# A change to a kernel

A Trainium2 kernel in Tile. Each change is traced through the code before it is run; then its result is given, and at the end why.

## The inputs

The reference program's inputs, by name, type and shape:

~~~text
x: float32 [16, 256, 256]
ctx_1024: float32 [16, 77, 256]
L0_attn_w_qkv: float32 [768, 256]
L0_attn_w_out: float32 [256, 256]
L0_attn_b_out: float32 [256]
L0_xattn_Wq: float32 [256, 256]
L0_xattn_bq: float32 [256]
L0_xattn_Wk: float32 [256, 256]
L0_xattn_bk: float32 [256]
L0_xattn_Wv: float32 [256, 256]
L0_xattn_bv: float32 [256]
L0_ffn_ln1_weight: float32 [256]
L0_ffn_ln1_bias: float32 [256]
L0_ffn_ln2_weight: float32 [256]
L0_ffn_ln2_bias: float32 [256]
L0_ffn_qkv_weight: float32 [384, 256]
L0_ffn_proj_weight: float32 [256, 256]
L0_ffn_router_weight: float32 [8, 256]
L0_ffn_moe_w1: float32 [8, 256, 512]
L0_ffn_moe_w2: float32 [8, 512, 256]
~~~

## The kernel

This version passes the check below.

~~~python
from contextlib import ExitStack
import concourse.bass as bass
import concourse.tile as tile
from concourse import mybir
from concourse.ap import dram_disjoint_views
from concourse.masks import make_identity
from concourse._compat import with_exitstack
FP = mybir.dt.float32
AF = mybir.ActivationFunctionType
ALU = mybir.AluOpType
AX = mybir.AxisListType
PSUM = bass.MemoryType.PSUM
P = 128
S = 16
N = 256
D = 256
NT = N // P
NC = D // P
H = 16
HD = D // H
G = 4
R = H // G
CTX = 77
NE = 8
FF = 512
NF = FF // P
HH = 8
KVW = P + HH
EPS = 1e-5
TURNS = (12, 4)
STEP = 2
DT = STEP * NT
BULK = 400
START_LAG = 2
END_LAG = 3
WE = NC * FF + NF * D
FP_I = mybir.dt.int32
def picks(n, d):
    def until(d):
        pairs = 2 * N * STEP * (d + 1)
        if d == n // STEP - 1:
            return (pairs + NE * (P - 1)) // P
        return max(0, -(-(pairs - NE * (P - 1)) // P))
    return until(d) - (until(d - 1) if d else 0)
@with_exitstack
def decoder_kernel(
    ctx: ExitStack,
    tc: tile.TileContext,
    x: bass.AP,
    ctxT: bass.AP,
    w_qkvT: bass.AP,
    w_outT: bass.AP,
    wqT: bass.AP,
    wkT: bass.AP,
    wvT: bass.AP,
    w_qkv3T: bass.AP,
    w_projT: bass.AP,
    w_routerT: bass.AP,
    cols: bass.AP,
    rows: bass.AP,
    w1: bass.AP,
    w2: bass.AP,
    out: bass.AP,
):
    nc = tc.nc
    const = ctx.enter_context(tc.tile_pool(name="const", bufs=1))
    io = ctx.enter_context(tc.tile_pool(name="io", bufs=2))
    one = ctx.enter_context(tc.tile_pool(name="one", bufs=1))
    two = ctx.enter_context(tc.tile_pool(name="two", bufs=2))
    small = ctx.enter_context(tc.tile_pool(name="small", bufs=3))
    hpool = ctx.enter_context(tc.tile_pool(name="hpool", bufs=2))
    ps_a = ctx.enter_context(tc.tile_pool(name="ps_a", bufs=2, space=PSUM))
    ps_k = ctx.enter_context(tc.tile_pool(name="ps_k", bufs=1, space=PSUM))
    ps_b = ctx.enter_context(tc.tile_pool(name="ps_b", bufs=1, space=PSUM))
    ps_e = ctx.enter_context(tc.tile_pool(name="ps_e", bufs=4, space=PSUM))
    def chunked(src, width, name):
        t = const.tile([P, src.shape[0] // P, width], FP, name=name)
        nc.sync.dma_start(out=t, in_=src.rearrange("(c p) o -> p c o", p=P))
        return t
    def load_x(b):
        t = io.tile([P, NT, D], FP, tag="xb", name=f"xb_{b}")
        nc.sync.dma_start(out=t, in_=x[b].rearrange("(t p) d -> p t d", p=P))
        return t
    def load_context(b0):
        t = two.tile([P, NC, 2 * CTX], FP, tag="ct", name=f"ct_{b0}")
        nc.sync.dma_start(
            out=t, in_=ctxT[:, b0 * CTX : (b0 + 2) * CTX].rearrange("(c p) n -> p c n", p=P)
        )
        return t
    x_next = [load_x(0)]
    wqkv_sb = chunked(w_qkvT, 3 * D, "wqkv_sb")
    rows_sb = const.tile([P, 2, D], FP, name="rows_sb")
    nc.sync.dma_start(out=rows_sb, in_=rows.partition_broadcast(P))
    wout_sb = chunked(w_outT, D, "wout_sb")
    cols_sb = const.tile([P, 6, NC], FP, name="cols_sb")
    nc.sync.dma_start(out=cols_sb, in_=cols)
    ct_next = [load_context(0)]
    wk_sb = chunked(wkT, D, "wk_sb")
    wv_sb = chunked(wvT, D, "wv_sb")
    wq_sb = chunked(wqT, D, "wq_sb")
    x_next.append(load_x(1))
    wqkv3_sb = chunked(w_qkv3T, D + 2 * G * HD, "wqkv3_sb")
    wproj_sb = chunked(w_projT, D, "wproj_sb")
    wr_sb = chunked(w_routerT, NE, "wr_sb")
    we_sb = const.tile([P, NE * WE], FP, name="we_sb")
    for e in range(NE):
        lo = e * WE
        nc.sync.dma_start(
            out=we_sb[:, lo : lo + NC * FF].rearrange("p (c f) -> p c f", c=NC),
            in_=w1[e].rearrange("(c p) f -> p c f", p=P),
        )
        nc.sync.dma_start(
            out=we_sb[:, lo + NC * FF : lo + WE].rearrange("p (c d) -> p c d", c=NF),
            in_=w2[e].rearrange("(c p) d -> p c d", p=P),
        )
    b_out, bv = rows_sb[:, 0, :], rows_sb[:, 1, :]
    bq, bk, ln1_w, ln1_b, ln2_w, ln2_b = (cols_sb[:, i, :] for i in range(6))
    ident = const.tile([P, P], FP, name="ident")
    make_identity(nc, ident)
    neg_half = const.tile([P, 4], FP, name="neg_half")
    nc.gpsimd.memset(neg_half, -0.5)
    bd = const.tile([P, KVW], FP, name="bd")
    nc.gpsimd.memset(bd, 1.0)
    for lo, width, pat in ((0, P, [[-HD, HH], [0, HD]]), (P, HH, [[-HD, HH]])):
        v = bd[:, lo : lo + width]
        if len(pat) == 2:
            v = v.rearrange("p (h m) -> p h m", m=HD)
        nc.gpsimd.affine_select(
            out=v, in_=v, pattern=pat, compare_op=ALU.is_ge, fill=0.0, base=0, channel_multiplier=1
        )
        nc.gpsimd.affine_select(
            out=v,
            in_=v,
            pattern=[[-s, n] for s, n in pat],
            compare_op=ALU.is_ge,
            fill=0.0,
            base=HD - 1,
            channel_multiplier=-1,
        )
    before = const.tile([P, NE, NE], FP, name="before")
    nc.gpsimd.memset(before, 1.0)
    nc.gpsimd.affine_select(
        out=before,
        in_=before,
        pattern=[[1, NE], [-1, NE]],
        compare_op=ALU.is_gt,
        fill=0.0,
        base=0,
        channel_multiplier=0,
    )
    earlier = const.tile([P, P], FP, name="earlier")
    ones = const.tile([P, P], FP, name="ones")
    nc.gpsimd.memset(ones, 1.0)
    nc.gpsimd.affine_select(
        out=earlier, in_=ones, pattern=[[1, P]], compare_op=ALU.is_gt, fill=0.0, base=0, channel_multiplier=-1
    )
    n_picks = max(picks(n, d) for n in TURNS for d in range(n // STEP))
    count_i = const.tile([P, max(n_picks, NE)], FP_I, name="count_i")
    nc.gpsimd.iota(count_i, pattern=[[1, max(n_picks, NE)]], base=0, channel_multiplier=0)
    count = const.tile([P, max(n_picks, NE)], FP, name="count")
    nc.vector.tensor_copy(count, count_i)
    region, slots_in, slots_out, scatters, first_slot, pad_slot = [], [], [], [], [], []
    for u, n in enumerate(TURNS):
        blocks = n * N // P + 1
        region.append(blocks)
        shape = [(NE * blocks + 2) * P, D]
        slots_in.append(tc.dram_tile(shape, FP, name=f"slots_in_{u}"))
        slots_out.append(tc.dram_tile(shape, FP, name=f"slots_out_{u}"))
        scatters.append(dram_disjoint_views(slots_in[u], 2 * NT * n + NE))
        for lst, rise in ((first_slot, 0), (pad_slot, 1)):
            ti = const.tile([P, NE], FP_I, name=f"slot_i_{u}_{rise}")
            nc.gpsimd.iota(ti, pattern=[[blocks * P, NE]], base=0, channel_multiplier=rise)
            tf = const.tile([P, NE], FP, name=f"slot_f_{u}_{rise}")
            nc.vector.tensor_copy(tf, ti)
            lst.append(tf)
    residual = tc.dram_tile([S, N, D], FP, name="residual")
    def clear_slots(x1):
        zeros = hpool.tile([P, FF], FP, tag="h", name="zeros")
        nc.vector.tensor_scalar(zeros, x1.rearrange("p t d -> p (t d)"), 0.0, None, ALU.mult)
        for u, blocks in enumerate(region):
            stand_in = slots_in[u][NE * blocks * P :, :].rearrange("(p r) d -> p (r d)", p=P)
            nc.scalar.dma_start(out=stand_in, in_=zeros)
            rows_of = slots_out[u].rearrange("(p r) d -> p (r d)", p=P)
            rows_of = rows_of.rearrange("p (k m) -> p k m", m=FF)
            k = rows_of.shape[1]
            nc.scalar.dma_start(out=rows_of, in_=zeros.unsqueeze(1).to_broadcast([P, k, FF]))
    at_all = const.tile([P, S * NT, 2], FP_I, name="at_all")
    ws_all = const.tile([P, S * NT, NE], FP, name="ws_all")
    v1 = const.tile([P, NT, NC, KVW], FP, name="v1")
    nc.gpsimd.memset(v1[:, :, :, P:], 1.0)
    k_all = const.tile([P, NT, G, S, HD], FP, name="k_all")
    v_all = const.tile([P, NT, G, HD, S], FP, name="v_all")
    def transposed(ps, src, name):
        pt = ps.tile([P, NC, N], FP, tag="pm", name=f"pt_{name}")
        for c in range(NC):
            for t in range(NT):
                nc.tensor.transpose(pt[:, c, bass.ts(t, P)], src[:, t, bass.ts(c, P)], ident)
        return pt
    def transposed_sb(ps, src, name):
        pt = transposed(ps, src, name)
        t = one.tile([P, NC, N], FP, tag="tTb" if ps is ps_b else "tTa", name=f"tT_{name}")
        nc.scalar.copy(t, pt)
        return t
    def project(dst, lhsT, rhs):
        for c in range(NC):
            nc.tensor.matmul(dst, lhsT=lhsT(c), rhs=rhs(c), start=(c == 0), stop=(c == NC - 1))
    def normalized(dst, src, nt, name):
        st = small.tile([P, 4, 6], FP, tag="bn_st", name=f"st_{name}")
        mv = small.tile([P, 4, 2], FP, tag="bn_mv", name=f"mv_{name}")
        for t in range(nt):
            nc.vector.bn_stats(st[:, t, :], src[:, t, :])
            nc.vector.bn_aggr(mv[:, t, :], st[:, t, :])
        rstd = small.tile([P, 4], FP, tag="rstd", name=f"rstd_{name}")
        nc.gpsimd.tensor_scalar(rstd[:, :nt], mv[:, :nt, 1], EPS, None, ALU.add)
        nc.gpsimd.tensor_tensor(rstd[:, :nt], rstd[:, :nt], neg_half[:, :nt], ALU.pow)
        shift = small.tile([P, 4], FP, tag="shift", name=f"shift_{name}")
        nc.vector.scalar_tensor_tensor(
            shift[:, :nt], mv[:, :nt, 0], -1.0, rstd[:, :nt], ALU.mult, ALU.mult
        )
        for t in range(nt):
            nc.scalar.activation(
                dst[:, t, :],
                src[:, t, :],
                AF.Identity,
                bias=shift[:, t : t + 1],
                scale=rstd[:, t : t + 1],
            )
    def elu_plus_one(dst, src, name):
        e = two.tile([P, N * NC], FP, tag="elu", name=f"elu_{name}")
        e = e[:, : src.free_size()]
        if len(src.shape) == 3:
            e = e.rearrange("p (a b) -> p a b", b=src.shape[2])
        nc.scalar.activation(e, src, AF.Relu, scale=-1.0)
        nc.scalar.activation(e, e, AF.Exp, scale=-1.0)
        nc.vector.scalar_tensor_tensor(dst, src, 0.0, e, ALU.max, ALU.add)
    def linear_attention(b, xb):
        xT = transposed_sb(ps_a, xb, f"x_{b}")
        pq = ps_a.tile([P, NC, N], FP, tag="pm", name=f"pq_{b}")
        for j in range(NC):
            project(pq[:, j, :], lambda c: wqkv_sb[:, c, bass.ts(j, P)], lambda c: xT[:, c, :])
        q = one.tile([P, NC, N], FP, tag="q1", name=f"q1_{b}")
        elu_plus_one(q, pq, f"q_{b}")
        k = one.tile([P, NT, D], FP, tag="k1", name=f"k1_{b}")
        v = v1
        for t in range(NT):
            pkv = ps_a.tile([P, 2 * D], FP, tag="pm", name=f"pkv_{b}_{t}")
            project(pkv, lambda c: xT[:, c, bass.ts(t, P)], lambda c: wqkv_sb[:, c, D:])
            elu_plus_one(k[:, t, :], pkv[:, :D], f"k_{b}_{t}")
            nc.scalar.copy(v[:, t, :, :P], pkv[:, D:].rearrange("p (j m) -> p j m", m=P))
        pkv = ps_a.tile([P, NC, KVW], FP, tag="pm", name=f"pks_{b}")
        for j in range(NC):
            for t in range(NT):
                nc.tensor.matmul(
                    pkv[:, j, :],
                    lhsT=k[:, t, bass.ts(j, P)],
                    rhs=v[:, t, j, :],
                    start=(t == 0),
                    stop=(t == NT - 1),
                )
        kv = one.tile([P, NC, KVW], FP, tag="kv", name=f"kv_{b}")
        nc.vector.tensor_tensor(kv, pkv, bd.unsqueeze(1).to_broadcast([P, NC, KVW]), ALU.mult)
        attn = one.tile([P, NT, D], FP, tag="attna", name=f"attn_{b}")
        for t in range(NT):
            pn = ps_a.tile([P, NC, KVW], FP, tag="pm", name=f"pn_{b}_{t}")
            for j in range(NC):
                nc.tensor.matmul(
                    pn[:, j, :], lhsT=q[:, j, bass.ts(t, P)], rhs=kv[:, j, :], start=True, stop=True
                )
            z = small.tile([P, NC, HH], FP, tag="z", name=f"z_{b}_{t}")
            nc.vector.tensor_scalar(z, pn[:, :, P:], 1e-6, None, ALU.add)
            nc.vector.reciprocal(z, z)
            nc.vector.tensor_tensor(
                attn[:, t, :].rearrange("p (j h m) -> p j h m", j=NC, m=HD),
                pn[:, :, :P].rearrange("p j (h m) -> p j h m", m=HD),
                z.unsqueeze(3).to_broadcast([P, NC, HH, HD]),
                ALU.mult,
            )
        yield
        aT = transposed_sb(ps_a, attn, f"a1_{b}")
        po = ps_a.tile([P, NT, D], FP, tag="pm", name=f"po1_{b}")
        for t in range(NT):
            project(po[:, t, :], lambda c: aT[:, c, bass.ts(t, P)], lambda c: wout_sb[:, c, :])
        y = one.tile([P, NT, D], FP, tag="x1", name=f"x1_{b}")
        nc.gpsimd.tensor_tensor(y, xb, b_out.unsqueeze(1).to_broadcast([P, NT, D]), ALU.add)
        nc.vector.tensor_tensor(y, po, y, ALU.add)
        normalized(y, y, NT, f"n1_{b}")
        return y
    def context_keys(b0, ct):
        pk = ps_a.tile([P, NC, 2 * CTX], FP, tag="pm", name=f"pk_{b0}")
        kT = two.tile([P, NC, 2 * CTX], FP, tag="kT", name=f"kT_{b0}")
        for j in range(NC):
            project(pk[:, j, :], lambda c: wk_sb[:, c, bass.ts(j, P)], lambda c: ct[:, c, :])
        for j in range(NC):
            nc.vector.tensor_scalar(kT[:, j, :], pk[:, j, :], bk[:, j : j + 1], None, ALU.add)
        return kT
    def cross_attention(b, x1, ct, kT):
        own = bass.ts(b % 2, CTX)
        pv = ps_a.tile([P, D], FP, tag="pm", name=f"pv_{b}")
        project(pv[:CTX, :], lambda c: ct[:, c, own], lambda c: wv_sb[:, c, :])
        v = one.tile([P, D], FP, tag="v2", name=f"v2_{b}")
        nc.vector.tensor_tensor(v[:CTX, :], pv[:CTX, :], bv[:CTX, :], ALU.add)
        xT = transposed_sb(ps_a, x1, f"x1_{b}")
        pq = ps_a.tile([P, NC, N], FP, tag="pm", name=f"pq2_{b}")
        for j in range(NC):
            project(pq[:, j, :], lambda c: wq_sb[:, c, bass.ts(j, P)], lambda c: xT[:, c, :])
        q = one.tile([P, NC, N], FP, tag="q2", name=f"q2_{b}")
        for j in range(NC):
            nc.scalar.activation(q[:, j, :], pq[:, j, :], AF.Identity, bias=bq[:, j : j + 1])
        psc = ps_a.tile([P, NT, CTX], FP, tag="pm", name=f"psc_{b}")
        for t in range(NT):
            project(psc[:, t, :], lambda c: q[:, c, bass.ts(t, P)], lambda c: kT[:, c, own])
        nmax = small.tile([P, NT], FP, tag="nmax", name=f"nmax_{b}")
        nc.vector.tensor_reduce(nmax, psc, AX.X, ALU.max, negate=True)
        p = one.tile([P, NT, CTX], FP, tag="p2", name=f"p2_{b}")
        total = small.tile([P, NT], FP, tag="total", name=f"total_{b}")
        for t in range(NT):
            nc.scalar.activation(
                p[:, t, :],
                psc[:, t, :],
                AF.Exp,
                bias=nmax[:, t : t + 1],
                accum_out=total[:, t : t + 1],
            )
        nc.vector.reciprocal(total, total)
        yield
        pt = ps_a.tile([P, NT, P], FP, tag="pm", name=f"ptp_{b}")
        for t in range(NT):
            nc.tensor.transpose(pt[:CTX, t, :], p[:, t, :], ident)
        pT = one.tile([P, NT, P], FP, tag="pT", name=f"pT_{b}")
        nc.scalar.copy(pT[:CTX], pt[:CTX])
        pa = ps_a.tile([P, NT, D], FP, tag="pm", name=f"pa_{b}")
        for t in range(NT):
            nc.tensor.matmul(pa[:, t, :], lhsT=pT[:CTX, t, :], rhs=v[:CTX, :], start=True, stop=True)
        y = two.tile([P, NT, D], FP, tag="x2", bufs=3, name=f"x2_{b}")
        for t in range(NT):
            nc.vector.scalar_tensor_tensor(
                y[:, t, :], pa[:, t, :], total[:, t : t + 1], x1[:, t, :], ALU.mult, ALU.add
            )
        normalized(y, y, NT, f"n2_{b}")
        return y
    def product(a, b, shape, name):
        n = shape[2] * shape[3]
        pr = two.tile([P, R * S * HD], FP, tag="prod", name=name)
        pr = pr[:, : R * n].rearrange("p (r i j) -> p r i j", r=R, j=shape[3])
        nc.vector.tensor_tensor(pr, a.to_broadcast(shape), b.to_broadcast(shape), ALU.mult)
        return pr
    def score_views(sc, n):
        sc = sc.rearrange("p t h s -> p (t h s)")[:, : NT * H * n]
        sc4 = sc.rearrange("p (t h n) -> p t h n", t=NT, n=n)
        return sc, sc4, sc.rearrange("p (a n) -> p a n", n=n)
    def scores(s, x2):
        n = s + 1
        y = one.tile([P, NT, D], FP, tag="yk", name=f"y3_{s}")
        normalized(y, x2, NT, f"n3_{s}")
        pt = transposed(ps_k, y, f"n3_{s}")
        xT = one.tile([P, NC, N], FP, tag="tTk", name=f"tT_n3_{s}")
        for c in range(NC):
            nc.scalar.activation(
                xT[:, c, :],
                pt[:, c, :],
                AF.Identity,
                bias=ln1_b[:, c : c + 1],
                scale=ln1_w[:, c : c + 1],
            )
        q = one.tile([P, NT, D], FP, tag="q3", name=f"q3_{s}")
        for t in range(NT):
            pq = ps_k.tile([P, D + 2 * G * HD], FP, tag="pm", name=f"pq3_{s}_{t}")
            project(pq, lambda c: xT[:, c, bass.ts(t, P)], lambda c: wqkv3_sb[:, c, :])
            nc.scalar.mul(q[:, t, :], pq[:, :D], 1.0 / HD**0.5)
            for kv, lo in ((k_all[:, t, :, s, :], D), (v_all[:, t, :, :, s], D + G * HD)):
                nc.scalar.copy(kv, pq[:, lo : lo + G * HD].rearrange("p (g d) -> p g d", d=HD))
        yield
        sc = two.tile([P, NT, H, S], FP, tag="sc", name=f"sc_{s}")
        _, sc4, _ = score_views(sc, n)
        for t in range(NT):
            with tc.high_priority(offset=-BULK):
                for g in range(G):
                    hs = slice(g * R, (g + 1) * R)
                    qh = q[:, t, g * R * HD : (g + 1) * R * HD].rearrange("p (r d) -> p r d", d=HD)
                    pr = product(
                        qh.unsqueeze(2),
                        k_all[:, t, g, :n, :].unsqueeze(1),
                        [P, R, n, HD],
                        f"qk_{s}_{t}_{g}",
                    )
                    nc.vector.tensor_reduce(sc4[:, t, hs, :], pr, AX.X, ALU.add)
            yield
        return sc
    def values(s, x2, sc):
        n = s + 1
        sc, sc4, sc3 = score_views(sc, n)
        mx = small.tile([P, NT * H], FP, tag="mx", name=f"mx_{s}")
        nc.vector.tensor_reduce(mx, sc3, AX.X, ALU.max)
        nc.vector.tensor_tensor(
            sc3, sc3, mx.unsqueeze(2).to_broadcast([P, NT * H, n]), ALU.subtract
        )
        nc.scalar.activation(sc, sc, AF.Exp)
        total = small.tile([P, NT * H], FP, tag="total3", name=f"total3_{s}")
        nc.vector.tensor_reduce(total, sc3, AX.X, ALU.add)
        nc.vector.reciprocal(total, total)
        yield
        attn = one.tile([P, NT, D], FP, tag="attnb", name=f"attn3_{s}")
        attn4 = attn.rearrange("p t (h d) -> p t h d", d=HD)
        with tc.high_priority(offset=-BULK):
            for t, g in ((t, g) for t in range(NT) for g in range(G)):
                hs = slice(g * R, (g + 1) * R)
                pr = product(
                    sc4[:, t, hs, :].unsqueeze(2),
                    v_all[:, t, g, :, :n].unsqueeze(1),
                    [P, R, HD, n],
                    f"pv_{s}_{t}_{g}",
                )
                nc.vector.tensor_reduce(attn4[:, t, hs, :], pr, AX.X, ALU.add)
        attn3 = attn.rearrange("p t (h d) -> p (t h) d", d=HD)
        nc.vector.tensor_tensor(
            attn3, attn3, total.unsqueeze(2).to_broadcast([P, NT * H, HD]), ALU.mult
        )
        yield
        aT = transposed_sb(ps_b, attn, f"a3_{s}")
        po = ps_b.tile([P, NT, D], FP, tag="pm", name=f"po3_{s}")
        for t in range(NT):
            project(po[:, t, :], lambda c: aT[:, c, bass.ts(t, P)], lambda c: wproj_sb[:, c, :])
        h = two.tile([P, NT, D], FP, tag="y4", bufs=STEP + 2, name=f"y4_{s}")
        nc.vector.tensor_tensor(h, po, x2, ALU.add)
        return h
    def router(xT, top, hot, name):
        gate = small.tile([P, NT, NE], FP, tag="gates", name=f"gates_{name}")
        pl = ps_b.tile([P, NT, NE], FP, tag="pm", name=f"pl_{name}")
        for t in range(NT):
            project(pl[:, t, :], lambda c: xT[:, c, bass.ts(t, P)], lambda c: wr_sb[:, c, :])
        nmax = small.tile([P, NT], FP, tag="nmax", name=f"nmaxg_{name}")
        nc.vector.tensor_reduce(nmax, pl, AX.X, ALU.max, negate=True)
        total = small.tile([P, NT], FP, tag="total", name=f"totalg_{name}")
        for t in range(NT):
            nc.scalar.activation(
                gate[:, t, :],
                pl[:, t, :],
                AF.Exp,
                bias=nmax[:, t : t + 1],
                accum_out=total[:, t : t + 1],
            )
        nc.vector.reciprocal(total, total)
        nc.vector.tensor_tensor(gate, gate, total.unsqueeze(2).to_broadcast([P, NT, NE]), ALU.mult)
        idx = small.tile([P, NT, NE], mybir.dt.uint32, tag="idx", name=f"idx_{name}")
        for t in range(NT):
            nc.vector.max(top[:, t, :], gate[:, t, :])
            nc.vector.max_index(idx[:, t, :], top[:, t, :], gate[:, t, :])
        idx_f = small.tile([P, NT, 2], FP, tag="idx_f", name=f"idx_f_{name}")
        nc.vector.tensor_copy(idx_f, idx[:, :, :2])
        for t in range(NT):
            shape = [P, 2, NE]
            nc.vector.tensor_tensor(
                hot[:, t, :, :],
                count[:, :NE].unsqueeze(1).to_broadcast(shape),
                idx_f[:, t, :].unsqueeze(2).to_broadcast(shape),
                ALU.is_equal,
            )
    def dispatch(u, d, b0, y4, hot, state):
        name = f"{u}_{d}"
        n, blocks = TURNS[u], region[u]
        ending = d == n // STEP - 1
        grid = [P, DT, NE]
        m = one.tile(grid, FP, tag="dm", name=f"dm_{name}")
        nc.vector.tensor_tensor(m, hot[:, :, 0, :], hot[:, :, 1, :], ALU.add)
        cm = two.tile([P, DT + 1, NE], FP, tag="dcm", name=f"dcm_{name}")
        if d:
            nc.vector.tensor_copy(cm[:, 0, :], state["cm"][:, DT, :])
        else:
            nc.vector.memset(cm[:, 0, :], 0.0)
        for t in range(DT):
            nc.vector.tensor_tensor(cm[:, t + 1, :], cm[:, t, :], m[:, t, :], ALU.add)
        pc = ps_b.tile([P, DT + 1, NE], FP, tag="pm", name=f"pc_{name}")
        nc.tensor.matmul(pc, lhsT=ones, rhs=cm, start=True, stop=False)
        nc.tensor.matmul(pc[:, :DT, :], lhsT=earlier, rhs=m, start=False, stop=True)
        slot = one.tile(grid, FP, tag="slot", name=f"slot_{name}")
        nc.vector.tensor_tensor(
            slot, pc[:, :DT, :], first_slot[u].unsqueeze(1).to_broadcast(grid), ALU.add
        )
        of = one.tile([P, DT, 2, NE], FP, tag="of", name=f"of_{name}")
        nc.vector.tensor_tensor(of, hot, slot.unsqueeze(2).to_broadcast([P, DT, 2, NE]), ALU.mult)
        at_f = small.tile([P, DT, 2], FP, tag="at_f", name=f"at_f_{name}")
        nc.vector.tensor_reduce(at_f, of, AX.X, ALU.add)
        at = at_all[:, b0 * NT : b0 * NT + DT, :]
        nc.vector.tensor_copy(at, at_f)
        total = small.tile([P, NE], FP, tag="cnt_f", name=f"cnt_f_{name}")
        nc.vector.tensor_copy(total, pc[:, DT, :])
        for t in range(DT):
            for i in range(2):
                nc.gpsimd.indirect_dma_start(
                    out=scatters[u][2 * (d * DT + t) + i],
                    out_offset=bass.IndirectOffsetOnAxis(ap=at[:, t, i : i + 1], axis=0),
                    in_=y4[t // NT][:, t % NT, :],
                    in_offset=None,
                )
        if ending:
            pad = small.tile([P, NE], FP_I, tag="pad", name=f"pad_{name}")
            nc.vector.tensor_tensor(pad, total, pad_slot[u], ALU.add)
            for e in range(NE):
                nc.gpsimd.indirect_dma_start(
                    out=scatters[u][2 * NT * n + e],
                    out_offset=bass.IndirectOffsetOnAxis(ap=pad[:, e : e + 1], axis=0),
                    in_=y4[e % STEP][:, e // STEP % NT, :],
                    in_offset=None,
                )
        k = picks(n, d)
        cnt = small.tile([P, NE], FP_I, tag="cnt", name=f"cnt_{name}")
        nc.vector.tensor_scalar(cnt, total, float(P - 1 if ending else 0), None, ALU.add)
        nc.vector.tensor_scalar(cnt, cnt, 7, None, ALU.logical_shift_right)
        free = small.tile([P, NE], FP, tag="free", name=f"free_{name}")
        if d:
            run = state["run"]
            nc.vector.tensor_tensor(free, cnt, run, ALU.subtract)
        else:
            run = small.tile([P, NE], FP, tag="run", name=f"run0_{name}")
            nc.vector.memset(run, 0.0)
            nc.vector.tensor_copy(free, cnt)
        sq = small.tile([P, NE, NE], FP, tag="sq", name=f"sq_{name}")
        nc.vector.tensor_tensor(sq, before, free.unsqueeze(1).to_broadcast([P, NE, NE]), ALU.mult)
        prior = small.tile([P, NE], FP, tag="prior", name=f"prior_{name}")
        nc.vector.tensor_reduce(prior, sq, AX.X, ALU.add)
        until = small.tile([P, NE], FP, tag="until", name=f"until_{name}")
        nc.vector.tensor_tensor(until, prior, free, ALU.add)
        shape = [P, k, NE]
        past = one.tile([P, n_picks, NE], FP, tag="past", name=f"past_{name}")[:, :k, :]
        nc.vector.tensor_tensor(
            past,
            count[:, :k].unsqueeze(2).to_broadcast(shape),
            until.unsqueeze(1).to_broadcast(shape),
            ALU.is_ge,
        )
        who = small.tile([P, n_picks], FP, tag="who", name=f"who_{name}")[:, :k]
        nc.vector.tensor_reduce(who, past, AX.X, ALU.add)
        nc.vector.tensor_tensor(
            past,
            count[:, :NE].unsqueeze(1).to_broadcast(shape),
            who.unsqueeze(2).to_broadcast(shape),
            ALU.is_equal,
        )
        shift = small.tile([P, NE], FP, tag="shift_b", name=f"shift_b_{name}")
        nc.vector.tensor_tensor(shift, run, prior, ALU.subtract)
        nc.vector.tensor_tensor(past, past, shift.unsqueeze(1).to_broadcast(shape), ALU.mult)
        row = small.tile([P, n_picks], FP, tag="row", name=f"row_{name}")[:, :k]
        nc.vector.tensor_reduce(row, past, AX.X, ALU.add)
        nc.vector.scalar_tensor_tensor(row, who, float(blocks), row, ALU.mult, ALU.add)
        nc.vector.tensor_tensor(row, row, count[:, :k], ALU.add)
        row_i = two.tile([P, n_picks], FP_I, tag="row_i", name=f"row_i_{name}")[:, :k]
        nc.vector.tensor_scalar(row_i, row, float(NE * blocks), float(P), ALU.min, ALU.mult)
        col = two.tile([P, n_picks], FP_I, tag="col", name=f"col_{name}")[:, :k]
        nc.vector.tensor_scalar(col, who, float(NE - 1), float(WE), ALU.min, ALU.mult)
        if not ending:
            took = small.tile([P, NE], FP, tag="took", name=f"took_{name}")
            nc.vector.tensor_scalar(took, prior, -1.0, float(k), ALU.mult, ALU.add)
            nc.vector.scalar_tensor_tensor(took, took, 0.0, free, ALU.max, ALU.min)
            ran = small.tile([P, NE], FP, tag="run", name=f"run_{name}")
            nc.vector.tensor_tensor(ran, run, took, ALU.add)
            state["run"], state["cm"] = ran, cm
        return k, row_i, col
    def attentions():
        for b in range(S):
            if b % 2 == 0:
                ct = ct_next.pop()
                if b + 2 < S:
                    ct_next.append(load_context(b + 2))
                kT = context_keys(b, ct)
            xb = x_next.pop(0)
            if b + 2 < S:
                x_next.append(load_x(b + 2))
            x1 = yield from linear_attention(b, xb)
            if b == 0:
                clear_slots(x1)
            yield
            x2s[b] = yield from cross_attention(b, x1, ct, kT)
            yield
    def scoring():
        for b in range(S):
            scored[b] = yield from scores(b, x2s[b])
            yield
    def routed():
        turns = [(u, i) for u, n in enumerate(TURNS) for i in range(n)]
        state = {}
        for b, (u, i) in enumerate(turns):
            if i % STEP == 0:
                y4 = []
                hot = two.tile([P, DT, 2, NE], FP, tag="hot", name=f"hot_{b}")
            x2 = x2s[b]
            y = yield from values(b, x2, scored.pop(b))
            nc.gpsimd.tensor_tensor(x2, x2, y, ALU.add)
            nc.sync.dma_start(out=residual[b].rearrange("(t p) d -> p t d", p=P), in_=x2)
            y4.append(y)
            normalized(y, y, NT, f"n4_{b}")
            yield
            pt = transposed(ps_b, y, f"n4_{b}")
            xT = one.tile([P, NC, N], FP, tag="tTb", name=f"tT_n4_{b}")
            for c in range(NC):
                nc.scalar.activation(
                    xT[:, c, :],
                    pt[:, c, :],
                    AF.Identity,
                    bias=ln2_b[:, c : c + 1],
                    scale=ln2_w[:, c : c + 1],
                )
            ts = slice(i % STEP * NT, (i % STEP + 1) * NT)
            router(xT, ws_all[:, b * NT : (b + 1) * NT, :], hot[:, ts, :, :], f"{b}")
            if i % STEP == STEP - 1:
                d = i // STEP
                chosen = dispatch(u, d, b - STEP + 1, y4, hot, state)
                rest = combined(b + 1 - TURNS[u], b + 1, u) if i == TURNS[u] - 1 else None
                dispatched.append((experts(u, d, *chosen), chosen[0], rest))
            yield
    def experts(u, d, k, row, col):
        most = NE * region[u] * P
        for b0 in range(0, k, 2):
            pair = range(b0, min(b0 + 2, k))
            px, xT, off, ph, h, pt, hT, po = ({} for _ in range(8))
            g = f"{u}_{d}"
            for b in pair:
                xs = hpool.tile([P, D], FP, tag="xs", bufs=4, name=f"xs_{g}_{b}")
                r = nc.sync.value_load(row[0:1, b : b + 1], min_val=0, max_val=most)
                nc.sync.dma_start(out=xs, in_=slots_in[u][bass.ds(r, P), :])
                px[b] = ps_e.tile([P, NC, P], FP, tag="pe", name=f"px_{g}_{b}")
                for c in range(NC):
                    nc.tensor.transpose(px[b][:, c, :], xs[:, bass.ts(c, P)], ident)
                xT[b] = hpool.tile([P, NC, P], FP, tag="xsT", name=f"xsT_{g}_{b}")
                for c in range(NC):
                    nc.scalar.activation(
                        xT[b][:, c, :],
                        px[b][:, c, :],
                        AF.Identity,
                        bias=ln2_b[:, c : c + 1],
                        scale=ln2_w[:, c : c + 1],
                    )
            for b in pair:
                off[b] = nc.tensor.value_load(col[0:1, b : b + 1], min_val=0, max_val=(NE - 1) * WE)
                ph[b] = ps_e.tile([P, FF], FP, tag="pe", name=f"ph_{g}_{b}")
                project(
                    ph[b], lambda c: xT[b][:, c, :], lambda c: we_sb[:, bass.ds(off[b] + c * FF, FF)]
                )
            for b in pair:
                h[b] = hpool.tile([P, FF], FP, tag="h", name=f"h_{g}_{b}")
                nc.scalar.activation(h[b], ph[b], AF.Gelu_apprx_tanh)
            for b in pair:
                pt[b] = ps_e.tile([P, NF, P], FP, tag="pe", name=f"phT_{g}_{b}")
                for f in range(NF):
                    nc.tensor.transpose(pt[b][:, f, :], h[b][:, bass.ts(f, P)], ident)
                hT[b] = hpool.tile([P, NF, P], FP, tag="hT", name=f"hT_{g}_{b}")
                nc.scalar.copy(hT[b], pt[b])
            for b in pair:
                po[b] = ps_e.tile([P, D], FP, tag="pe", name=f"po_{g}_{b}")
                for f in range(NF):
                    nc.tensor.matmul(
                        po[b],
                        lhsT=hT[b][:, f, :],
                        rhs=we_sb[:, bass.ds(off[b] + (NC * FF + f * D), D)],
                        start=(f == 0),
                        stop=(f == NF - 1),
                    )
                ys = hpool.tile([P, D], FP, tag="ys", name=f"ys_{g}_{b}")
                nc.scalar.copy(ys, po[b])
                r = nc.sync.value_load(row[0:1, b : b + 1], min_val=0, max_val=most)
                nc.sync.dma_start(out=slots_out[u][bass.ds(r, P), :], in_=ys)
            yield
    def combined(b0, b1, u):
        for b in range(b0, b1):
            acc = two.tile([P, NT, D], FP, tag="res", name=f"res_{b}")
            nc.sync.dma_start(out=acc, in_=residual[b].rearrange("(t p) d -> p t d", p=P))
            for t in range(NT):
                for i in range(2):
                    r = hpool.tile([P, D], FP, tag="r", name=f"r_{b}_{t}_{i}")
                    j = b * NT + t
                    nc.gpsimd.indirect_dma_start(
                        out=r,
                        out_offset=None,
                        in_=slots_out[u],
                        in_offset=bass.IndirectOffsetOnAxis(ap=at_all[:, j, i : i + 1], axis=0),
                    )
                    nc.vector.scalar_tensor_tensor(
                        acc[:, t, :], r, ws_all[:, j, i : i + 1], acc[:, t, :], ALU.mult, ALU.add
                    )
            normalized(acc, acc, NT, f"n5_{b}")
            nc.sync.dma_start(out=out[b].rearrange("(t p) d -> p t d", p=P), in_=acc)
            yield
    x2s, scored, dispatched, ending = {}, {}, [], []
    first, second, third = attentions(), scoring(), routed()
    while 0 not in x2s:
        next(first)
    while 0 not in scored:
        next(second)
        next(first)
    running, done, due = [], None, 0.0
    while done != S or running or ending:
        if done != S:
            done = next(third, S)
            next(second, None)
            next(first, None)
        for work, k, rest in dispatched:
            running.append([work, -(-k // 2) / (4 * STEP), START_LAG, rest])
        dispatched.clear()
        for job in running:
            job[2] -= 1
        if running and (running[0][2] < 0 or done == S):
            due += sum(job[1] for job in running if job[2] < 0)
            while running and (due >= 1 or done == S):
                due -= 1
                if next(running[0][0], S) == S:
                    rest = running.pop(0)[3]
                    if rest is not None:
                        ending.append([rest, END_LAG])
                if done == S:
                    break
        for e in ending:
            e[1] -= 1
        if ending and (ending[0][1] < 0 or (done == S and not running)):
            if next(ending[0][0], S) == S:
                ending.pop(0)
def kernel(**inputs):
    import numpy as np
    import concourse.bacc as bacc
    from concourse.bass_utils import run_bass_kernel_spmd
    a = {name: np.asarray(v) for name, v in inputs.items()}
    def turned(name):
        return np.ascontiguousarray(a[name].T)
    arrays = {
        "x": np.ascontiguousarray(a["x"]),
        "ctxT": np.ascontiguousarray(a["ctx_1024"].reshape(S * CTX, D).T),
        "w_qkvT": turned("L0_attn_w_qkv"),
        "w_outT": turned("L0_attn_w_out"),
        "wqT": turned("L0_xattn_Wq"),
        "wkT": turned("L0_xattn_Wk"),
        "wvT": turned("L0_xattn_Wv"),
        "w_qkv3T": turned("L0_ffn_qkv_weight"),
        "w_projT": turned("L0_ffn_proj_weight"),
        "w_routerT": turned("L0_ffn_router_weight"),
        "cols": np.ascontiguousarray(
            np.stack(
                [
                    a[name].reshape(NC, P).T
                    for name in (
                        "L0_xattn_bq",
                        "L0_xattn_bk",
                        "L0_ffn_ln1_weight",
                        "L0_ffn_ln1_bias",
                        "L0_ffn_ln2_weight",
                        "L0_ffn_ln2_bias",
                    )
                ],
                axis=1,
            )
        ),
        "rows": np.stack([a["L0_attn_b_out"], a["L0_xattn_bv"]]),
        "w1": np.ascontiguousarray(a["L0_ffn_moe_w1"]),
        "w2": np.ascontiguousarray(a["L0_ffn_moe_w2"]),
    }
    nc = bacc.Bacc("TRN2", target_bir_lowering=False, num_devices=1)
    ins = [
        nc.dram_tensor(f"in_{name}", v.shape, mybir.dt.from_np(v.dtype), kind="ExternalInput").ap()
        for name, v in arrays.items()
    ]
    out = nc.dram_tensor("out", (S, N, D), FP, kind="ExternalOutput").ap()
    with tile.TileContext(nc) as tc:
        decoder_kernel(tc, *ins, out)
    r = run_bass_kernel_spmd(nc, [{f"in_{name}": v for name, v in arrays.items()}], core_ids=[0])
    return r.results[0]["out"]
~~~

## The check

Each version is built for the chip and then run in the instruction-level simulator with its race detector on. The run must end, and the outputs must be finite and agree with the reference within bounds. A version can fail by a data race, a semaphore race, a deadlock, NaN or inf, wrong values, a read of memory that it has not written, or a refusal by the build. The simulator fills memory that was never written with NaN and refuses most reads of bytes that still belong to an earlier tile. Tile gives a tile its slot at its first write; tiles of one tag take their slots in the order in which the code first writes them, while other ready work may be reordered; a deadlock over slots is found when the kernel is built.

## Change 1, to the kernel above

~~~diff
--- before.py
+++ after.py
@@ -70,9 +70,10 @@
     small = ctx.enter_context(tc.tile_pool(name="small", bufs=3))
     hpool = ctx.enter_context(tc.tile_pool(name="hpool", bufs=2))
     ps_a = ctx.enter_context(tc.tile_pool(name="ps_a", bufs=2, space=PSUM))
+    ps_x = ctx.enter_context(tc.tile_pool(name="ps_x", bufs=1, space=PSUM))
     ps_k = ctx.enter_context(tc.tile_pool(name="ps_k", bufs=1, space=PSUM))
     ps_b = ctx.enter_context(tc.tile_pool(name="ps_b", bufs=1, space=PSUM))
-    ps_e = ctx.enter_context(tc.tile_pool(name="ps_e", bufs=4, space=PSUM))
+    ps_e = ctx.enter_context(tc.tile_pool(name="ps_e", bufs=3, space=PSUM))
     def chunked(src, width, name):
         t = const.tile([P, src.shape[0] // P, width], FP, name=name)
         nc.sync.dma_start(out=t, in_=src.rearrange("(c p) o -> p c o", p=P))
@@ -198,7 +199,7 @@
         return pt
     def transposed_sb(ps, src, name):
         pt = transposed(ps, src, name)
-        t = one.tile([P, NC, N], FP, tag="tTb" if ps is ps_b else "tTa", name=f"tT_{name}")
+        t = one.tile([P, NC, N], FP, tag=f"tT{ps.name}", name=f"tT_{name}")
         nc.scalar.copy(t, pt)
         return t
     def project(dst, lhsT, rhs):
@@ -247,6 +248,7 @@
             project(pkv, lambda c: xT[:, c, bass.ts(t, P)], lambda c: wqkv_sb[:, c, D:])
             elu_plus_one(k[:, t, :], pkv[:, :D], f"k_{b}_{t}")
             nc.scalar.copy(v[:, t, :, :P], pkv[:, D:].rearrange("p (j m) -> p j m", m=P))
+        yield
         pkv = ps_a.tile([P, NC, KVW], FP, tag="pm", name=f"pks_{b}")
         for j in range(NC):
             for t in range(NT):
@@ -280,13 +282,14 @@
         po = ps_a.tile([P, NT, D], FP, tag="pm", name=f"po1_{b}")
         for t in range(NT):
             project(po[:, t, :], lambda c: aT[:, c, bass.ts(t, P)], lambda c: wout_sb[:, c, :])
-        y = one.tile([P, NT, D], FP, tag="x1", name=f"x1_{b}")
+        yield
+        y = two.tile([P, NT, D], FP, tag="x1", name=f"x1_{b}")
         nc.gpsimd.tensor_tensor(y, xb, b_out.unsqueeze(1).to_broadcast([P, NT, D]), ALU.add)
         nc.vector.tensor_tensor(y, po, y, ALU.add)
         normalized(y, y, NT, f"n1_{b}")
         return y
     def context_keys(b0, ct):
-        pk = ps_a.tile([P, NC, 2 * CTX], FP, tag="pm", name=f"pk_{b0}")
+        pk = ps_x.tile([P, NC, 2 * CTX], FP, tag="pm", name=f"pk_{b0}")
         kT = two.tile([P, NC, 2 * CTX], FP, tag="kT", name=f"kT_{b0}")
         for j in range(NC):
             project(pk[:, j, :], lambda c: wk_sb[:, c, bass.ts(j, P)], lambda c: ct[:, c, :])
@@ -295,18 +298,19 @@
         return kT
     def cross_attention(b, x1, ct, kT):
         own = bass.ts(b % 2, CTX)
-        pv = ps_a.tile([P, D], FP, tag="pm", name=f"pv_{b}")
+        pv = ps_x.tile([P, D], FP, tag="pm", name=f"pv_{b}")
         project(pv[:CTX, :], lambda c: ct[:, c, own], lambda c: wv_sb[:, c, :])
         v = one.tile([P, D], FP, tag="v2", name=f"v2_{b}")
         nc.vector.tensor_tensor(v[:CTX, :], pv[:CTX, :], bv[:CTX, :], ALU.add)
-        xT = transposed_sb(ps_a, x1, f"x1_{b}")
-        pq = ps_a.tile([P, NC, N], FP, tag="pm", name=f"pq2_{b}")
+        xT = transposed_sb(ps_x, x1, f"x1_{b}")
+        pq = ps_x.tile([P, NC, N], FP, tag="pm", name=f"pq2_{b}")
         for j in range(NC):
             project(pq[:, j, :], lambda c: wq_sb[:, c, bass.ts(j, P)], lambda c: xT[:, c, :])
         q = one.tile([P, NC, N], FP, tag="q2", name=f"q2_{b}")
         for j in range(NC):
             nc.scalar.activation(q[:, j, :], pq[:, j, :], AF.Identity, bias=bq[:, j : j + 1])
-        psc = ps_a.tile([P, NT, CTX], FP, tag="pm", name=f"psc_{b}")
+        yield
+        psc = ps_x.tile([P, NT, CTX], FP, tag="pm", name=f"psc_{b}")
         for t in range(NT):
             project(psc[:, t, :], lambda c: q[:, c, bass.ts(t, P)], lambda c: kT[:, c, own])
         nmax = small.tile([P, NT], FP, tag="nmax", name=f"nmax_{b}")
@@ -323,14 +327,15 @@
             )
         nc.vector.reciprocal(total, total)
         yield
-        pt = ps_a.tile([P, NT, P], FP, tag="pm", name=f"ptp_{b}")
+        pt = ps_x.tile([P, NT, P], FP, tag="pm", name=f"ptp_{b}")
         for t in range(NT):
             nc.tensor.transpose(pt[:CTX, t, :], p[:, t, :], ident)
         pT = one.tile([P, NT, P], FP, tag="pT", name=f"pT_{b}")
         nc.scalar.copy(pT[:CTX], pt[:CTX])
-        pa = ps_a.tile([P, NT, D], FP, tag="pm", name=f"pa_{b}")
+        pa = ps_x.tile([P, NT, D], FP, tag="pm", name=f"pa_{b}")
         for t in range(NT):
             nc.tensor.matmul(pa[:, t, :], lhsT=pT[:CTX, t, :], rhs=v[:CTX, :], start=True, stop=True)
+        yield
         y = two.tile([P, NT, D], FP, tag="x2", bufs=3, name=f"x2_{b}")
         for t in range(NT):
             nc.vector.scalar_tensor_tensor(
@@ -555,21 +560,23 @@
             nc.vector.tensor_tensor(ran, run, took, ALU.add)
             state["run"], state["cm"] = ran, cm
         return k, row_i, col
-    def attentions():
+    def beginning():
+        for b in range(S):
+            xb = x_next.pop(0)
+            if b + 2 < S:
+                x_next.append(load_x(b + 2))
+            x1s[b] = yield from linear_attention(b, xb)
+            if b == 0:
+                clear_slots(x1s[b])
+            yield
+    def crossing():
         for b in range(S):
             if b % 2 == 0:
                 ct = ct_next.pop()
                 if b + 2 < S:
                     ct_next.append(load_context(b + 2))
                 kT = context_keys(b, ct)
-            xb = x_next.pop(0)
-            if b + 2 < S:
-                x_next.append(load_x(b + 2))
-            x1 = yield from linear_attention(b, xb)
-            if b == 0:
-                clear_slots(x1)
-            yield
-            x2s[b] = yield from cross_attention(b, x1, ct, kT)
+            x2s[b] = yield from cross_attention(b, x1s[b], ct, kT)
             yield
     def scoring():
         for b in range(S):
@@ -590,7 +597,7 @@
             normalized(y, y, NT, f"n4_{b}")
             yield
             pt = transposed(ps_b, y, f"n4_{b}")
-            xT = one.tile([P, NC, N], FP, tag="tTb", name=f"tT_n4_{b}")
+            xT = one.tile([P, NC, N], FP, tag=f"tT{ps_b.name}", name=f"tT_n4_{b}")
             for c in range(NC):
                 nc.scalar.activation(
                     xT[:, c, :],
@@ -679,19 +686,18 @@
             normalized(acc, acc, NT, f"n5_{b}")
             nc.sync.dma_start(out=out[b].rearrange("(t p) d -> p t d", p=P), in_=acc)
             yield
-    x2s, scored, dispatched, ending = {}, {}, [], []
-    first, second, third = attentions(), scoring(), routed()
-    while 0 not in x2s:
-        next(first)
-    while 0 not in scored:
-        next(second)
-        next(first)
+    x1s, x2s, scored, dispatched, ending = {}, {}, {}, [], []
+    strands = [beginning(), crossing(), scoring(), routed()]
+    for n, made in enumerate((x1s, x2s, scored)):
+        while 0 not in made:
+            for strand in strands[n::-1]:
+                next(strand)
     running, done, due = [], None, 0.0
     while done != S or running or ending:
         if done != S:
-            done = next(third, S)
-            next(second, None)
-            next(first, None)
+            for strand in strands[::-1]:
+                if next(strand, S) == S and strand is strands[-1]:
+                    done = S
         for work, k, rest in dispatched:
             running.append([work, -(-k // 2) / (4 * STEP), START_LAG, rest])
         dispatched.clear()
~~~

### Trace

1. Hunks in order.
 - Pools: `ps_x` is new with one buffer, and `ps_e` drops from 4 to 3.
 - `transposed_sb` tags by `ps.name`, so tags `tTps_a`, `tTps_x`, `tTps_b` replace `tTa`, `tTb`.
 - `linear_attention` gains a `yield` before `pks` and one after `po1`; `x1` moves from `one` to `two`.
 - `context_keys` and `cross_attention` take `ps_x` for every PSUM tile, with yields after `q2` and after `pa`.
 - `attentions` splits into `beginning` and `crossing`, joined by `x1s`.
 - The `n4` tile of `routed` follows the tag rename.
 - The driver becomes a list of four strands.

2. PSUM room. Each of these tiles is at most 512 fp32 per partition: `[P, NC, N]` is 2·256·4 = 2048 bytes, and `pkv` `[P, 2*D]` is the same. Each buffer is therefore one bank. Banks: 2 + 1 + 1 + 1 + 3 = 8, and the Trainium skill's PSUM page gives eight per partition. It fits exactly.

3. SBUF room. Growth is 2048 for the third `tT` tag in place of two, and 2048 for the second `x1` buffer. The total is large, so bytes follow.
 - `const`: `we_sb` is 8·2048·4 = 65536; the other weights, rows and cols come to 21616; `k_all` and `v_all` 16384; `v1` 2176; masks, identity, counts (`n_picks` = 22), slot tables, `at_all` and `ws_all` 4064. Sum 109776.
 - `io`: 4096.
 - `one`: four `tT` tags 8192, and the rest (q1, k1, kv, attna, v2, q2, p2, pT, yk, q3, attnb, dispatch tiles) 19304. Sum 27496.
 - `two`: ct 2464, kT 2464, elu 4096, x2 6144, prod 8192, sc 4096, y4 8192, x1 4096, res 4096, dispatch tiles 1184. Sum 45024.
 - `small`: 1392·3 = 4176.
 - `hpool`: xs 4096, xsT 2048, h 4096, hT 4096, ys 2048, r 2048. Sum 18432.
 Total 209000, and about 500 more if each tile is rounded to 32 bytes. The SBUF page gives about 208 KiB usable, 212992 bytes. Roughly 3.4 KiB remains, so the build has room.

4. Do the strands stay in step? Calls per image:
 - `beginning`: after the k/v copies, after `attn`, after `po1`, and at the end: 4.
 - `crossing`: after `q2`, after `reciprocal`, after `pa`, end: 4.
 - `scoring`: after the projections, one per `t` (2), end: 4.
 - `routed`: two inside `values`, one after `normalized`, one at the end: 4.
 All four have period 4.

5. Startup by hand. With n = 0, `strands[0::-1]` is `[beginning]`; the fourth call sets `x1s[0]`. With n = 1 the list is `[crossing, beginning]`: four trips set `x2s[0]`, then `x1s[1]`. With n = 2 it is `[scoring, crossing, beginning]`: four trips set `scored[0]`, `x2s[1]`, `x1s[2]`. The main loop then runs routed b, scoring b+1, crossing b+2, beginning b+3. A middle trip, b = 7: routed 7 pops `scored[7]`, stored one group earlier; crossing 9 reads `x1s[9]`, stored on the last call of the previous group. No KeyError arises. At the end, exhausted strands return S, but only `strand is strands[-1]` sets `done`. A yield returns None, so the comparison with 16 is not met early.

6. Can a single-buffer tag block itself across the new yields? `po1` in `ps_a` stays live across a yield, and `pa` in `ps_x` likewise. The next writer of `ps_a` is `beginning` of b+1, after the read `nc.vector.tensor_tensor(y, po, y, ALU.add)`. The next writer of `ps_x` is `pk` or `pv` of b+1, after the loop that reads `pa`. No other strand uses either pool. q1, k1, kv and attna belong to `beginning` alone; q2, v2, p2, pT to `crossing` alone; each is last read before its successor's first write. `tTps_b` is used by `routed` only.

7. `x1`: crossing b last reads `x1[:, t, :]` on its fourth call, and beginning b+1 writes `x1_{b+1}` on the fourth call of the same trip, after it in code order. Two buffers cover this with one spare. `clear_slots(x1s[0])` reads `x1_0` before crossing 0 starts, and its DRAM writes still come before any scatter in code order.

8. `x2`, three buffers: routed b finishes with `x2_b` on its third call (the residual DMA), while crossing b+2 writes `x2_{b+2}` on its fourth. At most b, b+1 and b+2 are held.

9. The shared `small` tags deserve a count, because `total_b` now lives from call 2 to call 4 of `crossing`. In between, `router` writes `totalg` on call 4 of `routed`, which runs first in that trip. That makes two live tiles out of `bufs=3`. `nmax` dies within its segment. The `normalized` tags never span a yield.

10. Does `load_x(b + 2)` deadlock? Its slot is that of `xb_b`, whose last read (`nc.gpsimd.tensor_tensor(y, xb, ...)`) comes later in the code. That read depends on `xb_b`, the weights, and slots released by earlier work, never on `xb_{b+2}`. The load can sit while other ready work proceeds, so there is no cycle. `ct`: `load_context(b+2)` reuses the slot of `ct_{b-2}`, finished at crossing b−1.

11. `ps_e` with 3, for one pair: px0→s0, px1→s1, ph0→s2, ph1→s0 once xT0 is copied, phT0→s1 once xT1 is copied, phT1→s2 after gelu 0, po0→s0 after gelu 1, po1→s1 after the hT0 copy. Every release stands earlier in the code than the writer that needs it. An odd tail only shortens this. Jobs advance one at a time from `running[0]`.

12. Operands: the moved tiles keep their engines; GpSimd touches only `xb`, `b_out` and `y` in SBUF, never PSUM. `v1` is now read after a yield, but its next overwrite is image b+1 of the same strand, a dependency on one tile that Tile orders. `ps.name` is a builder attribute; the pools were created with `name=`, and nothing printed speaks against it.

13. Weighing. No fault was met. The riskiest new access is crossing's late read of `total_b` and `x1_b` after the extra yield; `bufs=3` on `small`, the two `x1` buffers and the reverse strand order close it. Residual doubt lies in the 3.4 KiB of SBUF margin and in `ps.name`. The forecast is that the version passes.

Verdict before the run: it passes the check (chance of passing: 88 in 100).

### Result

The version passed the check.

## Why change 1 passed

A near version deadlocked:

~~~text
DeadlockException: Deadlock detected!
Tile res_2_8782 (needed by I-8783, InstDMACopy from kernel.py::671) is waiting for a slot of tag 'res' of pool 'two' (bufs=2); all of that tag's slots are held by res_0_8554, res_1_8619.
Tile ct_12_4382 (needed by I-4383, InstDMACopy from kernel.py::87) is waiting for a slot of tag 'ct' of pool 'two' (bufs=2); all of that tag's slots are held by ct_10_3205, ct_8_2197.
Tile x1_10_2807 (needed by I-2808, InstTensorTensor from kernel.py::286) is waiting for a slot of tag 'x1' of pool 'two' (bufs=2); all of that tag's slots are held by x1_8_2138, x1_9_2452.
[cut]
~~~

From that version to this one:

~~~diff
--- before.py
+++ after.py
@@ -283,4 +283,5 @@
         for t in range(NT):
             project(po[:, t, :], lambda c: aT[:, c, bass.ts(t, P)], lambda c: wout_sb[:, c, :])
+        yield
         y = two.tile([P, NT, D], FP, tag="x1", name=f"x1_{b}")
         nc.gpsimd.tensor_tensor(y, xb, b_out.unsqueeze(1).to_broadcast([P, NT, D]), ALU.add)
~~~

The two-slot tag `x1` was the easiest place to break: `beginning` writes it and `crossing` reads it late. The `yield` after `project(po[:, t, :], ...)` gives `beginning` four calls per image, like the other strands. Counting main-loop trips by m, `x1_{b+2}` is then written at m = 4b, after the last read of `x1_b` at m = 4b−4.

Without that line an image takes three calls. `x1_{b+2}` comes at m = 3b−2, so `beginning` gains on the readers. `x1_10` falls at m = 22; `total_8` and the last read of `x1_8` fall at m = 26 and 28. The message shows this: `x1_10_2807` waits, slots held by `x1_8_2138`, `x1_9_2452`.

The likely ring, since the printed message is cut: `x1_10` holds up its `normalized`; the `bn_st` tile of `n4_5` (m = 23) comes next in that tag; `totalg_5` (m = 24) needs it; `total_8` must follow `totalg_5` in tag `total`; the last read of `x1_8` needs `total_8`. By this count the ring first closes at `x1_10`, the `x1` tile that the message names. The waits of `res` and `ct` look like consequences.

The deciding rule, first writes of a tag in code order, comes from the check's text; that a slot stays taken until its tile's last read fits the message's "held by". The near version yields no program for a chip.

The trace in hindsight. The forecast was right. Step 4 decided it, by counting four calls for every strand, and step 7 turned that into slot order for `x1`. Recounted: 209000 bytes of SBUF, eight PSUM banks, `n_picks` = 22, the `ps_e` slots and the trips of step 5 all agree with the code. No step that the forecast rests on proved false; in step 12 the word "only" is too strong, since `normalized` also runs GpSimd on `mv`, `rstd` and `neg_half`, all of them in SBUF.

Step 9 counted live tiles of `total` but did not follow tag order between strands, the likely path of the near deadlock. Step 12 rested on a guess about `ps.name`; the pass settles that for the builder, and also the SBUF margin of step 3.

To carry over. When a strand is split into interleaved generators that hand tiles on through a tag with few slots, count the yields per item in each strand: a producer with fewer calls per item than its reader runs ahead until its slots are gone. Follow also the small tags that the strands share, since their first writes keep code order.
